# A change to a kernel

A Trainium2 kernel in raw Bass for eight cores. Each change is traced through the code before it is run; then its result is given, and at the end why.

## The inputs

From the reference program:

~~~python
kernel_name = 'mk_sandwich_d1_jaxref_4096_87aedc'
def setup_inputs(seed: int = 0):
    np.random.seed(seed)
    _w = jnp.asarray
    def _L0_attn_setup():
        import jax, jax.numpy as jnp
        import numpy as np
        BLOCK_H = 32
        BLOCK_W = 32
        N_FEAT = 4096
        K_FEAT = 4096
        key = jax.random.key(seed)
        k1, k2, k3 = jax.random.split(key, 3)
        data = jax.random.normal(k1, (4, 1024, K_FEAT), dtype=jnp.float32)
        weight = jax.random.normal(k2, (N_FEAT, K_FEAT), dtype=jnp.float32) * 0.02
        nb, kb = (N_FEAT // BLOCK_H, K_FEAT // BLOCK_W)
        block_pattern = jax.random.randint(k3, (nb, kb), 0, 2, dtype=jnp.int32)
        mask = jnp.repeat(jnp.repeat(block_pattern, BLOCK_H, axis=0), BLOCK_W, axis=1)
        return {'data': data, 'weight': weight, 'mask': mask}
    _L0_attn_in = _L0_attn_setup()
    def _L0_ffn_setup():
        import jax, jax.numpy as jnp
        import numpy as np
        N_EXPERTS = 28
        TOP_K = 2
        RANK = 8
        LORA_ALPHA = 16
        SCALING = LORA_ALPHA / RANK
        TEMP = 1.0
        key = jax.random.key(seed)
        ks = jax.random.split(key, 5)
        B, S, D_IN, D_OUT = (4, 2048, 4096, 4096)
        x = jax.random.normal(ks[0], (B, S, D_IN), dtype=jnp.float32)
        base_W = jax.random.normal(ks[1], (D_OUT, D_IN), dtype=jnp.float32) * (1.0 / np.sqrt(D_IN))
        gate_W = jax.random.normal(ks[2], (N_EXPERTS, D_IN), dtype=jnp.float32) * (1.0 / np.sqrt(D_IN))
        lora_A = jax.random.normal(ks[3], (N_EXPERTS, RANK, D_IN), dtype=jnp.float32) * (1.0 / np.sqrt(D_IN))
        lora_B = jax.random.normal(ks[4], (N_EXPERTS, D_OUT, RANK), dtype=jnp.float32) * 0.01
        return {'x': x, 'base_W': base_W, 'gate_W': gate_W, 'lora_A': lora_A, 'lora_B': lora_B}
    _L0_ffn_in = _L0_ffn_setup()
    _d = {
        "L0_attn_data": _L0_attn_in["data"],
        "L0_attn_weight": _L0_attn_in["weight"],
        "L0_attn_mask": _L0_attn_in["mask"],
        "L0_ffn_base_W": _L0_ffn_in["base_W"],
        "L0_ffn_gate_W": _L0_ffn_in["gate_W"],
        "L0_ffn_lora_A": _L0_ffn_in["lora_A"],
        "L0_ffn_lora_B": _L0_ffn_in["lora_B"],
    }
    _x0 = _d["L0_attn_data"]
    _d["L0_attn_data"] = jax.random.normal(jax.random.fold_in(jax.random.key(seed), 1), (1, 16384, 4096), dtype=_x0.dtype)
    del _x0
    return _d
~~~

## The kernel

This version passes the check below. Parts that the changes do not touch are left out, as marked.

~~~python
import numpy as np
import ml_dtypes
import concourse.bass as bass
import concourse.mybir as mybir
from concourse.bass_utils import run_bass_kernel_spmd
F32 = mybir.dt.float32
BF16 = mybir.dt.bfloat16
I32 = mybir.dt.int32
AF = mybir.ActivationFunctionType
ALU = mybir.AluOpType
AX = mybir.AxisListType
NEG_BIG = -1e30
EPS = 1e-5
RSQRT_SEED = 1597463007.0
D = 4096
T = 2048
NT = 16
KC = 32
SW = 512
NW = 256
NE = 28
R = 8
ER = NE * R
AGW = ER + NE
SCALING = 2.0
SLOT = 16 * SW
G0 = list(range(0, 8))
G1 = list(range(8, 16))
ALL = G0 + G1
BANKS = 8
class Job:
    def __init__(self, n0, nw, col, pieces, tiles, sub=4):
        self.n0 = n0
        self.nw = nw
        self.col = col
        self.pieces = pieces
        self.tiles = tiles
        self.subs = [tiles[i:i + sub] for i in range(0, len(tiles), sub)]
def jobs():
    a, b, n = [], [], 0
    for j in range(2):
        a.append(Job(j * NW, NW, j, [(n, 0, 32)], ALL))
        n += 1
    for w, tiles in ((1, ALL), (2, ALL), (3, ALL), (4, ALL), (5, G0), (6, G0),
                     (7, ALL), (6, G1), (5, G1)):
        a.append(Job(w * SW, SW, w + 1, [(n, 0, 16), (n + 1, 16, 32)], tiles))
        n += 2
    ag = [n]
    n += 1
    for w in range(7):
        b.append(Job(w * SW, SW, w, [(n, 0, 16), (n + 1, 16, 32)], G0))
        n += 2
    ag.append(n)
    n += 1
    b.append(Job(7 * SW, SW, 7, [(n, 0, 16), (n + 1, 16, 32)], ALL))
    n += 2
    for w in range(6, -1, -1):
        b.append(Job(w * SW, SW, w, [(n, 0, 16), (n + 1, 16, 32)], G1,
                     sub=1 if w == 0 else 4))
        n += 2
    return a, ag, b
JA, AG_ITEM, JB = jobs()
NCA = 9
NCB = 8
def steps():
    for t in range(4):
        yield "tp", None, [t]
        yield "a", JA[0], [t]
    for t in range(4):
        yield "a", JA[1], [t]
    for t in range(4, NT):
        yield "tp", None, [t]
        yield "a", JA[0], [t]
        yield "a", JA[1], [t]
    for job in JA[2:]:
        for sub in job.subs:
            yield "a", job, sub
    for t in G0:
        yield "h", 0, [t]
    for job in JB[:7]:
        for sub in job.subs:
            yield "b", job, sub
    for t in G1:
        yield "h", 1, [t]
    for job in JB[7:]:
        for sub in job.subs:
            yield "b", job, sub
class Count:
    def __init__(self):
        self.unit_free = []
        self.out_of = {}
        self.store_of = {}
        self.sub_done = {}
        self.item_free = {}
        self.jobs_out = {}
        ev = hu = m = first = 0
        for kind, job, tiles in steps():
            if kind == "tp":
                for _ in range(4):
                    ev += 1
                    self.unit_free.append(("ev", ev))
            elif kind == "h":
                hu += 1
                self.unit_free.append(("hu", hu))
                if tiles[0] in (G0[-1], G1[-1]):
                    self.item_free[AG_ITEM[job]] = ("hs", hu)
# ... lines 107 to 120 left out
CNT = Count()
# ... lines 122 to 129 left out
    ag = agf.reshape(KC, 128, AGW).transpose(1, 0, 2)
# ... lines 131 to 142 left out
def build(nc, io):
    x_ap, xp_ap, y_ap = io["x"], io["xp"], io["y"]
    wtn, wtw, mk, bw = io["wtn"], io["wtw"], io["mk"], io["bw"]
    ag, lb, id_ap = io["ag"], io["lb"], io["id"]
    stg = {"a": nc.dram_tensor("stga", [NT, 128, D], BF16).ap(),
           "b": nc.dram_tensor("stgb", [NT, 128, D], BF16).ap()}
    x1s = nc.dram_tensor("x1s", [NT, 128, D], BF16).ap()
    from contextlib import ExitStack
    st_ = ExitStack()
    sb = lambda name, shape, dt: st_.enter_context(nc.sbuf_tensor(name, shape, dt))
    sem = lambda name: st_.enter_context(nc.semaphore(name))
    pair = lambda n: [sem(n + "0"), sem(n + "1")]
    xT = sb("xT", [128, NT * D], BF16)
    ring = sb("ring", [128, 3 * SLOT], BF16)
    misc = sb("misc", [128, 12288], BF16)
    evs = sb("evs", [128, 2 * 1024], BF16)
    reg = sb("reg", [128, 4096], BF16)
    hfb = sb("hfb", [128, 512], BF16)
    ident = sb("ident", [128, 128], BF16)
    acol = sb("acol", [128, NT * NCA], F32)
    qcol = sb("qcol", [128, NT * NCA], F32)
    bm = sb("bm", [128, 128], F32)
    msum = sb("msum", [128, 128], F32)
    bst = sb("bst", [128, 48], F32)
    sst = sb("sst", [128, 576], F32)
    ps = [st_.enter_context(nc.psum_tensor(f"ps{i}", [128, 512], F32))
          for i in range(BANKS)]
    off = {}
    cur = 0
    for name, n in (("mv", 2), ("v1", 4), ("hv", 4), ("t4", 4), ("r0", NT),
                    ("nm0", NT), ("asum", 4), ("qsum", 4), ("mu", 4),
                    ("rA", NT), ("mrA", NT), ("r1", 1), ("rB", NT),
                    ("mrB", NT), ("lg", 4 * NE), ("m8", 32), ("i1", 8),
                    ("i2", 8), ("z1", NE), ("z2", NE), ("k1", 4 * NE),
                    ("k2", 4 * NE)):
        off[name] = cur
        cur += n
    assert cur <= 576
    gx = sb("gx", [128, 64], F32)
    goff = {"d": 0, "e": 4, "o": 8, "p1": 12, "p2": 16, "t": 20, "c1": 24,
            "c2": 28, "t3": 32}
    def S(name, i=0, n=1):
        return sst[:, off[name] + i:off[name] + i + n]
    def G(name, i=0, n=1):
        return gx[:, goff[name] + i:goff[name] + i + n]
    def slot(t):
        return xT[:, t * D:(t + 1) * D]
    def lhsT(t, k):
        return xT[:, t * D + k * 128:t * D + (k + 1) * 128]
    def slot3(t):
        return slot(t).rearrange("p (k z) -> p k z", k=KC, z=128)
    def wslot(item, n=SLOT):
        b = (item % 3) * SLOT
        return ring[:, b:b + n]
    def xset(t):
        return t % 2 if t < 12 else 0
    def xprev(t):
        return t - 2 if t < 12 else (10 if t == 12 else t - 1)
    def xuse(t):
        return t // 2 if t < 12 else t - 12 + 6
    def xf(t):
        if xset(t) == 0:
            return misc[:, 0:8192].bitcast(F32)
        return xT[:, 12 * D:14 * D].bitcast(F32)
    def xn(t):
        return misc[:, 8192:12288] if xset(t) == 0 else slot(14)
    hb = misc[:, 8192:12288]
    def xr(n):
        b = n % 4
        return misc[:, b * 2048:(b + 1) * 2048].bitcast(F32)
    def mpiece(q):
        return reg[:, (q % 2) * 2048:(q % 2 + 1) * 2048]
    def hbt(g):
        return reg[:, 0:2048] if g == 0 else misc[:, 0:2048]
    def lbt(j):
        return reg[:, 2048 + (j % 2) * 1024:2048 + (j % 2 + 1) * 1024]
    def fz(t):
        return slot(4 * (t % 2))
    def fx(t):
        return slot(4 * (t % 2) + 1)
    def fo(t):
        b = 4 * (t % 2) + 2
        return xT[:, b * D:(b + 2) * D].bitcast(F32)
    s_w = [sem(f"s_w{i}") for i in range(3)]
    s_m = pair("s_m"); s_lb = pair("s_lb"); s_x = pair("s_x")
    s_st = pair("s_st"); s_id = sem("s_id")
    s_y = [sem(f"s_y{i}") for i in range(2)]
    s_xr = [sem(f"s_xr{i}") for i in range(4)]
    s_x1w = pair("s_x1w"); s_hT = pair("s_hT"); s_hb = pair("s_hb")
    s_z = pair("s_z"); s_fx = pair("s_fx"); s_out = pair("s_out")
    c_tp = sem("c_tp"); c_mm = sem("c_mm"); c_hs = sem("c_hs")
    c_ra = sem("c_ra"); c_ev = sem("c_ev"); c_hu = sem("c_hu")
    c_xn = sem("c_xn"); c_r0 = sem("c_r0"); c_mr = sem("c_mr")
    c_wm = sem("c_wm"); c_v = sem("c_v"); c_x1 = sem("c_x1")
    c_h = sem("c_h"); c_hf = sem("c_hf"); c_d = sem("c_d")
    c_e = sem("c_e"); c_y = sem("c_y")
    free_sem = {"ev": c_ev, "hu": c_hu, "hs": c_hs, "ra": c_ra, "mm": c_mm}
    def wait_bank(eng, u):
        if u >= BANKS:
            what, n = CNT.unit_free[u - BANKS]
            eng.wait_ge(free_sem[what], n)
    def wait_store(eng, d):
        for e in (d, d - 1):
            if e >= 0:
                eng.wait_ge(s_st[e % 2], 16 * (e // 2 + 1))
    def wait_use(eng, pr, n):
        eng.wait_ge(pr[n % 2], 16 * (n // 2 + 1))
    NPIECE = 64
    with nc.Block() as block:
        @block.gpsimd
        def _(g):
            def mask_of(q0, n):
                for q in range(q0, q0 + n):
                    if q >= 2:
                        g.wait_ge(c_mr, q - 1)
                    g.dma_start(mpiece(q), mk[q // 8][:, (q % 8) * 2048:
                                                      (q % 8 + 1) * 2048]
                                ).then_inc(s_m[q % 2], 16)
            def weights(item, dst, src):
                if item >= 3:
                    what, n = CNT.item_free[item - 3]
                    g.wait_ge(free_sem[what], n)
                g.dma_start(dst, src).then_inc(s_w[item % 3], 16)
            def a_piece(job, h):
                item = job.pieces[h][0]
                if job.nw == NW:
                    src = wtn[job.n0 // NW]
                else:
                    src = wtw[job.n0 // SW - 1][h]
                weights(item, wslot(item), src)
            def b_job(j):
                job = JB[j]
                w = job.n0 // SW
                if j >= 2:
                    before = JB[j - 2]
                    g.wait_ge(c_mm, CNT.jobs_out["b", before.n0,
                                                 before.tiles[-1]])
                else:
                    g.wait_ge(c_mr, NPIECE)
                g.dma_start(lbt(j), lb[w]).then_inc(s_lb[j % 2], 16)
                for h in range(2):
                    item = job.pieces[h][0]
                    weights(item, wslot(item), bw[w][h])
            mask_of(0, 4)
            a_piece(JA[0], 0)
            mask_of(4, 4)
            a_piece(JA[1], 0)
            mask_of(8, 8)
            a_piece(JA[2], 0)
            made = 16
            for j in range(2, len(JA)):
                if made < NPIECE:
                    mask_of(made, 8)
                    made += 8
                a_piece(JA[j], 1)
                if j + 1 < len(JA):
                    a_piece(JA[j + 1], 0)
            weights(AG_ITEM[0], wslot(AG_ITEM[0], KC * AGW), ag)
            for j in range(7):
                b_job(j)
            weights(AG_ITEM[1], wslot(AG_ITEM[1], KC * AGW), ag)
            for j in range(7, len(JB)):
                b_job(j)
        @block.sync
        def _(sy):
            sy.dma_start(ident[:], id_ap).then_inc(s_id, 16)
            for t in range(NT):
                if t >= 2:
                    sy.wait_ge(c_xn, xprev(t) + 1)
                sy.dma_start(xf(t), xp_ap[t * 128:(t + 1) * 128, :]
                             ).then_inc(s_x[xset(t)], 16)
            def load_y(t):
                wait_store(sy, CNT.store_of["a", t])
                sy.dma_start(slot(t), stg["a"][t]).then_inc(s_y[t % 2], 16)
            def load_xr(t, c):
                n = t * 4 + c
                if n >= 4:
                    sy.wait_ge(c_x1, n - 3)
                sy.dma_start(xr(n), x_ap[t * 128:(t + 1) * 128,
                                         c * 1024:(c + 1) * 1024]
                             ).then_inc(s_xr[n % 4], 16)
            def between(tiles):
                for t in tiles[:2]:
                    load_y(t)
                for c in range(4):
                    load_xr(tiles[0], c)
                for t in tiles:
                    if t + 1 in tiles:
                        for c in range(4):
                            load_xr(t + 1, c)
                    sy.wait_ge(c_x1, 4 * (t + 1))
                    sy.dma_start(x1s[t], slot(t)).then_inc(s_x1w[t % 2], 16)
                    if t + 2 in tiles:
                        load_y(t + 2)
                    sy.wait_ge(c_h, t + 1)
                    wait_use(sy, s_x1w, t)
                    for q in range(2):
                        sy.dma_start(
                            slot3(t)[:, 16 * q:16 * (q + 1), :],
                            hb[:, 2048 * q:2048 * (q + 1)].rearrange(
                                "t (k z) -> t k z", k=16, z=128),
                            transpose=True).then_inc(s_hT[t % 2], 16)
            def gates(g, tiles):
                for t in tiles:
                    sy.wait_ge(c_hf, t + 1)
                    i = t % 8
                    sy.dma_start(
                        hbt(g).rearrange("p (k z) -> p k z", k=2, z=1024)[
                            :, :, i * 128:(i + 1) * 128],
                        hfb[:, (t % 2) * 256:(t % 2 + 1) * 256].rearrange(
                            "t (k z) -> t k z", k=2, z=128),
                        transpose=True).then_inc(s_hb[t % 2], 16)
            between(G0)
            gates(0, G0)
            between(G1)
            gates(1, G1)
            def load_final(t):
                if t == 0:
                    wait_store(sy, CNT.store_of["b", G0[-1]])
                wait_store(sy, CNT.store_of["b", t])
                if t >= 2:
                    sy.wait_ge(c_y, 2 * (t - 1))
                sy.dma_start(fz(t), stg["b"][t]).then_inc(s_z[t % 2], 16)
                sy.dma_start(fx(t), x1s[t]).then_inc(s_fx[t % 2], 16)
            load_final(0)
            load_final(1)
            for t in range(NT):
                for q in range(2):
                    sy.wait_ge(c_y, 2 * t + q + 1)
                    sy.dma_start(y_ap[t * 128:(t + 1) * 128,
                                      q * 2048:(q + 1) * 2048],
                                 fo(t)[:, q * 2048:(q + 1) * 2048]
                                 ).then_inc(s_out[t % 2], 16)
                if t + 2 < NT:
                    load_final(t + 2)
            sy.wait_ge(s_out[0], 32 * (NT // 2))
            sy.wait_ge(s_out[1], 32 * (NT // 2))
        @block.tensor
        def _(pe):
            u = 0
            hs = 0
            seen = set()
            def bank(n):
                return ps[n % BANKS]
            def piece_ready(kind, item):
                if item in seen:
                    return
                seen.add(item)
                if kind == "a":
                    pe.wait_ge(c_wm, item + 1)
                else:
                    pe.wait_ge(s_w[item % 3], 16 * (item // 3 + 1))
            def token_ready(kind, t):
                if (kind, t) in seen:
                    return
                seen.add((kind, t))
                if kind == "a":
                    pe.wait_ge(c_ev, tp_done[t])
                else:
                    pe.wait_ge(s_hT[t % 2], 32 * (t // 2 + 1))
            tp_done = {}
            n = 0
            for kind, job, tiles in steps():
                if kind == "tp":
                    n += 4
                    tp_done[tiles[0]] = n
                elif kind != "h":
                    n += len(tiles)
            for kind, job, tiles in steps():
                if kind == "tp":
                    t = tiles[0]
                    if t == 0:
                        pe.wait_ge(s_id, 16)
                    pe.wait_ge(c_xn, t + 1)
                    for q in range(4):
                        wait_bank(pe, u)
                        for k in range(8):
                            ins = pe.transpose(
                                bank(u)[:].bitcast(BF16)[:, k * 128:(k + 1) * 128],
                                xn(t)[:, (8 * q + k) * 128:(8 * q + k + 1) * 128],
                                ident[:])
                        ins.then_inc(c_tp, 1)
                        u += 1
                elif kind == "h":
                    t = tiles[0]
                    piece_ready("h", AG_ITEM[job])
                    token_ready("b", t)
                    wait_bank(pe, u)
                    w = wslot(AG_ITEM[job])
                    for k in range(KC):
                        ins = pe.matmul(bank(u)[:, 0:AGW], lhsT(t, k),
                                        w[:, k * AGW:(k + 1) * AGW],
                                        start=(k == 0), stop=(k == KC - 1))
                    ins.then_inc(c_hs, 1)
                    u += 1
                else:
# ... lines 439 to 441 left out
                    for h, (item, k0, k1) in enumerate(job.pieces):
                        last = h == len(job.pieces) - 1
                        piece_ready(kind, item)
                        w = wslot(item)
                        for i, t in enumerate(tiles):
                            b = bank(u + i)
                            if h == 0:
                                token_ready(kind, t)
                                wait_bank(pe, u + i)
                            for k in range(k0, k1):
                                ins = pe.matmul(
# ... lines 453 to 456 left out
                            if last and low:
                                wait_use(pe, s_lb, j)
                                if ("g", t) not in seen:
                                    seen.add(("g", t))
                                    pe.wait_ge(s_hb[t % 2], 16 * (t // 2 + 1))
                                for c in range(2):
                                    z = c * 1024 + (t % 8) * 128
                                    ins = pe.matmul(
# ... lines 465 to 467 left out
                            if last:
                                ins.then_inc(c_mm, 1)
                            elif tiles[-1] == job.tiles[-1] and t == tiles[-1]:
                                ins.then_inc(c_ra, 1)
                    u += len(tiles)
        @block.scalar
        def _(sc):
            u = 0
            tp = 0
            m = 0
            ev = 0
            for kind, job, tiles in steps():
                if kind == "tp":
                    t = tiles[0]
                    sc.wait_ge(c_r0, t + 1)
                    if t >= 2:
                        sc.wait_ge(c_tp, 4 * (xprev(t) + 1))
                    sc.activation(xn(t), xf(t), AF.Identity,
                                  bias=S("nm0", t), scale=S("r0", t)
                                  ).then_inc(c_xn, 1)
                    for q in range(4):
                        tp += 1
                        sc.wait_ge(c_tp, tp)
                        sc.activation(slot(t)[:, q * 1024:(q + 1) * 1024],
                                      ps[u % BANKS][:].bitcast(BF16), AF.Copy
                                      ).then_inc(c_ev, 1)
                        ev += 1
                        u += 1
                elif kind == "h":
                    t = tiles[0]
                    if t % 4 == 3:
                        sc.wait_ge(c_d, t // 4 + 1)
                        sc.activation(G("e", 0, 4), G("d", 0, 4), AF.Exp
                                      ).then_inc(c_e, 1)
                    u += 1
                else:
                    for t in tiles:
# ... lines 505 to 507 left out
                        m += 1
                        sc.wait_ge(c_mm, m)
                        if half == 0 and d >= 2:
                            wait_use(sc, s_st, d - 2)
                        e0 = (d % 2) * 1024 + half * 512
                        p = ps[u % BANKS][:, 0:job.nw]
                        sc.activation(evs[:, e0:e0 + job.nw], p, AF.Copy,
                                      accum_out=acol[:, col:col + 1])
                        sc.activation(p, p, AF.Square,
                                      accum_out=qcol[:, col:col + 1]
                                      ).then_inc(c_ev, 1)
                        ev += 1
                        u += 1
# ... lines 521 to 528 left out
                        else:
                            dst = stg[kind][first[1]:t + 1, :,
                                            job.n0:job.n0 + job.nw].transpose(
                                                [1, 0, 2])
                        sc.wait_ge(c_ev, ev)
                        sc.dma_start(dst, src).then_inc(s_st[d % 2], 16)
        @block.vector
        def _(v):
            nv = {"n": 0}
            def vf(ins):
                ins.then_inc(c_v, 1)
                nv["n"] += 1
            def vw():
                v.wait_ge(c_v, nv["n"])
            def rsqrt(out, n):
                vw()
                vf(v.tensor_scalar(S("hv", 0, n), S("v1", 0, n), -0.5, None,
                                   ALU.mult))
                vf(v.tensor_scalar(out.bitcast(I32), S("v1", 0, n).bitcast(I32),
                                   -0.5, RSQRT_SEED, ALU.mult, ALU.add))
                for _ in range(3):
                    vw()
                    vf(v.tensor_tensor(S("t4", 0, n), out, out, ALU.mult))
                    vw()
                    vf(v.tensor_tensor(S("t4", 0, n), S("t4", 0, n),
                                       S("hv", 0, n), ALU.mult))
                    vw()
                    vf(v.scalar_tensor_tensor(out, S("t4", 0, n), 1.5, out,
                                              ALU.add, ALU.mult))
            def mask_of(q0, n):
                for q in range(q0, q0 + n):
                    v.wait_ge(s_m[q % 2], 16 * (q // 2 + 1))
                    v.tensor_reduce(msum[:, 2 * q:2 * q + 2],
                                    mpiece(q).rearrange("p (b z) -> p b z",
                                                        b=2, z=1024),
                                    AX.X, ALU.add).then_inc(c_mr, 1)
                v.wait_ge(c_mr, q0 + n)
                vf(v.tensor_scalar(bm[:, 2 * q0:2 * (q0 + n)],
                                   msum[:, 2 * q0:2 * (q0 + n)], 0.0, None,
                                   ALU.is_gt))
            def masked(job, h):
                item, k0, k1 = job.pieces[h]
                w3 = wslot(item).rearrange("p (k n) -> p k n", k=k1 - k0,
                                           n=job.nw)
                vw()
                v.wait_ge(s_w[item % 3], 16 * (item // 3 + 1))
                nb = job.nw // 32
                for b in range(nb):
                    c = job.n0 // 32 + b
                    ins = v.tensor_scalar(w3[:, :, b * 32:(b + 1) * 32],
                                          w3[:, :, b * 32:(b + 1) * 32],
                                          bm[:, c:c + 1], None, ALU.mult)
                ins.then_inc(c_wm, 1)
            def token_stats(t):
                v.wait_ge(s_x[xset(t)], 16 * (xuse(t) + 1))
                for c in range(8):
                    vf(v.bn_stats(bst[:, 6 * c:6 * c + 6],
                                  xf(t)[:, 512 * c:512 * (c + 1)]))
                vw()
                vf(v.bn_aggr(S("mv", 0, 2), bst[:]))
                vw()
                vf(v.tensor_scalar(S("v1"), S("mv", 1), EPS, None, ALU.add))
                rsqrt(S("r0", t), 1)
                vw()
                v.scalar_tensor_tensor(S("nm0", t), S("mv", 0), -1.0,
                                       S("r0", t), ALU.mult, ALU.mult
                                       ).then_inc(c_r0, 1)
            def out_stats(kind, tiles, nc_, rname, mname):
                v.wait_ge(c_ev, CNT.sub_done[kind, tiles[-1]])
                t0 = tiles[0]
                a3 = acol[:, t0 * NCA:(t0 + 4) * NCA].rearrange(
                    "p (t c) -> p t c", t=4, c=NCA)[:, :, 0:nc_]
                q3 = qcol[:, t0 * NCA:(t0 + 4) * NCA].rearrange(
                    "p (t c) -> p t c", t=4, c=NCA)[:, :, 0:nc_]
                vf(v.tensor_reduce(S("asum", 0, 4), a3, AX.X, ALU.add))
                vf(v.tensor_reduce(S("qsum", 0, 4), q3, AX.X, ALU.add))
                vw()
                vf(v.tensor_scalar(S("mu", 0, 4), S("asum", 0, 4), 1.0 / D,
                                   None, ALU.mult))
                vw()
                vf(v.tensor_tensor(S("t4", 0, 4), S("mu", 0, 4),
                                   S("mu", 0, 4), ALU.mult))
                vw()
                vf(v.scalar_tensor_tensor(S("v1", 0, 4), S("qsum", 0, 4),
                                          1.0 / D, S("t4", 0, 4), ALU.mult,
                                          ALU.subtract))
                vw()
                vf(v.tensor_scalar(S("v1", 0, 4), S("v1", 0, 4), 0.0, EPS,
                                   ALU.max, ALU.add))
                rsqrt(S(rname, t0, 4), 4)
                vw()
                vf(v.tensor_tensor(S(mname, t0, 4), S("mu", 0, 4),
                                   S(rname, t0, 4), ALU.mult))
                vw()
            def between(t):
                if t % 4 == 0:
                    out_stats("a", list(range(t, t + 4)), NCA, "rA", "mrA")
                wait_use(v, s_y, t)
                y = slot(t)
                for c in range(4):
                    n = 4 * t + c
                    v.wait_ge(s_xr[n % 4], 16 * (n // 4 + 1))
                    vf(v.tensor_scalar(xr(n), xr(n), S("mrA", t), None,
                                       ALU.subtract))
                    vw()
                    yc = y[:, 1024 * c:1024 * (c + 1)]
                    v.scalar_tensor_tensor(yc, yc, S("rA", t), xr(n), ALU.mult,
                                           ALU.add).then_inc(c_x1, 1)
                    v.wait_ge(c_x1, n + 1)
                    for e in range(2):
                        vf(v.bn_stats(bst[:, 12 * c + 6 * e:12 * c + 6 * e + 6],
                                      yc[:, 512 * e:512 * (e + 1)]))
                vw()
                vf(v.bn_aggr(S("mv", 0, 2), bst[:]))
                vw()
                vf(v.tensor_scalar(S("v1"), S("mv", 1), EPS, None, ALU.add))
                rsqrt(S("r1"), 1)
                vw()
                if t >= 1:
                    v.wait_ge(s_hT[(t - 1) % 2], 32 * ((t - 1) // 2 + 1))
                v.tensor_scalar(hb, y, S("mv", 0), S("r1"), ALU.subtract,
                                ALU.mult).then_inc(c_h, 1)
            def unit_of_h():
                out, n = {}, 0
                for kind, job, tiles in steps():
                    if kind == "h":
                        out[tiles[0]] = n
                    n += 4 if kind == "tp" else len(tiles)
                return out
            hu = unit_of_h()
            def gates(tiles):
# ... lines 660 to 683 left out
                v.tensor_tensor(G("d", 0, 4).unsqueeze(2), m3[:, :, 1:2],
                                m3[:, :, 0:1], ALU.subtract).then_inc(c_d, 1)
                v.wait_ge(c_e, tiles[0] // 4 + 1)
                vf(v.tensor_scalar(G("o", 0, 4), G("e", 0, 4), 1.0, None,
# ... lines 688 to 702 left out
                for i, t in enumerate(tiles):
# ... lines 704 to 707 left out
                    vf(v.scalar_tensor_tensor(S("k1", i * NE, NE),
                                              S("k1", i * NE, NE), G("c1", i),
                                              S("k2", i * NE, NE), ALU.mult,
                                              ALU.add))
                    vw()
                    if t >= 2:
                        wait_use(v, s_hb, t - 2)
                    z = (t % 2) * 256
                    v.tensor_tensor(
                        hfb[:, z:z + ER].rearrange("p (e r) -> p e r", e=NE,
                                                   r=R),
                        p[:, 0:ER].rearrange("p (e r) -> p e r", e=NE, r=R),
                        S("k1", i * NE, NE).unsqueeze(2).to_broadcast(
                            [128, NE, R]),
                        ALU.mult).then_inc(c_hu, 1)
                    v.wait_ge(c_hu, t + 1)
                    vf(v.tensor_copy(hfb[:, z + ER:z + 256], G("t3", 0, 32)))
                    vw()
                    v.tensor_copy(G("o", 0, 1), G("p1", 0, 1)).then_inc(c_hf, 1)
            def final(t):
                if t % 4 == 0:
                    out_stats("b", list(range(t, t + 4)), NCB, "rB", "mrB")
                wait_use(v, s_fx, t)
                if t >= 2:
                    v.wait_ge(s_out[t % 2], 32 * (t // 2))
                for q in range(2):
                    r = slice(2048 * q, 2048 * (q + 1))
                    vf(v.tensor_scalar(fo(t)[:, r], fx(t)[:, r], S("mrB", t),
                                       None, ALU.subtract))
                    if q == 0:
                        wait_use(v, s_z, t)
                    vw()
                    v.scalar_tensor_tensor(fo(t)[:, r], fz(t)[:, r],
                                           S("rB", t), fo(t)[:, r], ALU.mult,
                                           ALU.add).then_inc(c_y, 1)
            vf(v.memset(S("i1", 0, 8), NEG_BIG))
            vf(v.memset(S("i2", 0, 8), NEG_BIG))
            vf(v.memset(gx[:], 0.0))
            token_stats(0)
            mask_of(0, 4)
            token_stats(1)
# ... lines 749 to 767 left out
                    made += 8
            masked(JA[8], 1)
            masked(JA[9], 0)
            for t in range(4):
                between(t)
            masked(JA[9], 1)
            between(4)
            masked(JA[10], 0)
            between(5)
            between(6)
            masked(JA[10], 1)
            between(7)
            gates(G0[0:4])
            gates(G0[4:8])
            for t in G1:
                between(t)
            gates(G1[0:4])
            gates(G1[4:8])
            for t in ALL:
                final(t)
    st_.close()
    return nc
def kernel(L0_attn_data, L0_attn_weight, L0_attn_mask, L0_ffn_base_W,
# ... lines 791 to 806 left out
    io["x"] = nc.dram_tensor("x", [T, D], F32, kind="ExternalInput").ap()
    io["xp"] = nc.dram_tensor("xp", [T, D], F32, kind="ExternalInput").ap()
    io["y"] = nc.dram_tensor("y", [T, D], F32, kind="ExternalOutput").ap()
    for nm, dt_ in (("wtn", F32), ("wtw", F32), ("mk", I32), ("bw", F32),
                    ("ag", F32), ("lb", F32), ("id", BF16)):
        io[nm] = nc.dram_tensor(nm, list(host[nm].shape), dt_,
# ... lines 813 to 824 left out
~~~

## The check

Each version is built for the chip and then run in the instruction-level simulator with its race detector on. The run must end, and the outputs must be finite and agree with the reference within bounds. A version can fail by a data race, a semaphore race, a deadlock, NaN or inf, wrong values, a read of memory that it has not written, or a refusal by the build. The simulator fills memory that was never written with NaN and refuses most reads of bytes that still belong to an earlier tile.

## Change 1, to the kernel above

~~~diff
--- before.py
+++ after.py
@@ -41,48 +41,66 @@
     for j in range(2):
         a.append(Job(j * NW, NW, j, [(n, 0, 32)], ALL))
         n += 1
-    for w, tiles in ((1, ALL), (2, ALL), (3, ALL), (4, ALL), (5, G0), (6, G0),
-                     (7, ALL), (6, G1), (5, G1)):
+    for w, tiles in ((1, ALL), (2, ALL), (3, ALL), (4, G0), (5, G0), (6, G0),
+                     (7, ALL), (6, G1), (5, G1), (4, G1)):
         a.append(Job(w * SW, SW, w + 1, [(n, 0, 16), (n + 1, 16, 32)], tiles))
         n += 2
     ag = [n]
     n += 1
-    for w in range(7):
-        b.append(Job(w * SW, SW, w, [(n, 0, 16), (n + 1, 16, 32)], G0))
-        n += 2
-    ag.append(n)
-    n += 1
-    b.append(Job(7 * SW, SW, 7, [(n, 0, 16), (n + 1, 16, 32)], ALL))
-    n += 2
-    for w in range(6, -1, -1):
-        b.append(Job(w * SW, SW, w, [(n, 0, 16), (n + 1, 16, 32)], G1,
-                     sub=1 if w == 0 else 4))
+    for w, tiles in ((0, G0), (1, G0), (2, G0), (3, ALL), (4, ALL), (5, ALL),
+                     (6, ALL), (7, ALL), (2, G1), (1, G1), (0, G1)):
+        if w == 3:
+            ag.append(n)
+            n += 1
+        b.append(Job(w * SW, SW, w, [(n, 0, 16), (n + 1, 16, 32)], tiles,
+                     sub=1 if (w, tiles) == (0, G1) else 4))
         n += 2
     return a, ag, b
 JA, AG_ITEM, JB = jobs()
 NCA = 9
 NCB = 8
+BEHIND = {2: [0], 3: [1], 4: [2], 5: [3, 4], 6: [5], 7: [6, 7]}
 def steps():
+    yield "tp", None, [0]
     for t in range(4):
-        yield "tp", None, [t]
+        yield "tp", None, [t + 1]
         yield "a", JA[0], [t]
     for t in range(4):
         yield "a", JA[1], [t]
     for t in range(4, NT):
-        yield "tp", None, [t]
+        if t + 1 < NT:
+            yield "tp", None, [t + 1]
         yield "a", JA[0], [t]
         yield "a", JA[1], [t]
-    for job in JA[2:]:
+    for job in JA[2:8]:
         for sub in job.subs:
             yield "a", job, sub
+    for sub in JA[8].subs[:2]:
+        yield "a", JA[8], sub
+    n = 0
+    for job in JA[8:]:
+        for sub in job.subs[-2:]:
+            yield "a", job, sub
+            for t in BEHIND.get(n, []):
+                yield "th", None, [t]
+            n += 1
     for t in G0:
         yield "h", 0, [t]
-    for job in JB[:7]:
-        for sub in job.subs:
+    n = 0
+    for job in JB[:4]:
+        for sub in job.subs[:2]:
+            if job is JB[0]:
+                yield "tg", None, sub
             yield "b", job, sub
+            for t in BEHIND.get(n, []):
+                yield "th", None, [t + 8]
+            n += 1
     for t in G1:
         yield "h", 1, [t]
-    for job in JB[7:]:
+    for sub in JB[3].subs[2:]:
+        yield "tg", None, sub
+        yield "b", JB[3], sub
+    for job in JB[4:]:
         for sub in job.subs:
             yield "b", job, sub
 class Count:
@@ -93,12 +111,19 @@
         self.sub_done = {}
         self.item_free = {}
         self.jobs_out = {}
+        self.rows_done = {}
         ev = hu = m = first = 0
         for kind, job, tiles in steps():
-            if kind == "tp":
+            if kind in ("tp", "th"):
                 for _ in range(4):
                     ev += 1
                     self.unit_free.append(("ev", ev))
+                self.rows_done[kind, tiles[0]] = ev
+            elif kind == "tg":
+                ev += 1
+                self.unit_free.append(("ev", ev))
+                for t in tiles:
+                    self.rows_done[kind, t] = ev
             elif kind == "h":
                 hu += 1
                 self.unit_free.append(("hu", hu))
@@ -157,27 +182,26 @@
     misc = sb("misc", [128, 12288], BF16)
     evs = sb("evs", [128, 2 * 1024], BF16)
     reg = sb("reg", [128, 4096], BF16)
-    hfb = sb("hfb", [128, 512], BF16)
     ident = sb("ident", [128, 128], BF16)
     acol = sb("acol", [128, NT * NCA], F32)
     qcol = sb("qcol", [128, NT * NCA], F32)
     bm = sb("bm", [128, 128], F32)
     msum = sb("msum", [128, 128], F32)
     bst = sb("bst", [128, 48], F32)
-    sst = sb("sst", [128, 576], F32)
+    sst = sb("sst", [128, 584], F32)
     ps = [st_.enter_context(nc.psum_tensor(f"ps{i}", [128, 512], F32))
           for i in range(BANKS)]
     off = {}
     cur = 0
-    for name, n in (("mv", 2), ("v1", 4), ("hv", 4), ("t4", 4), ("r0", NT),
+    for name, n in (("mv", 4), ("v1", 4), ("hv", 4), ("t4", 4), ("r0", NT),
                     ("nm0", NT), ("asum", 4), ("qsum", 4), ("mu", 4),
-                    ("rA", NT), ("mrA", NT), ("r1", 1), ("rB", NT),
+                    ("rA", NT), ("mrA", NT), ("r1", 2), ("rB", NT),
                     ("mrB", NT), ("lg", 4 * NE), ("m8", 32), ("i1", 8),
                     ("i2", 8), ("z1", NE), ("z2", NE), ("k1", 4 * NE),
                     ("k2", 4 * NE)):
         off[name] = cur
         cur += n
-    assert cur <= 576
+    assert cur <= 584
     gx = sb("gx", [128, 64], F32)
     goff = {"d": 0, "e": 4, "o": 8, "p1": 12, "p2": 16, "t": 20, "c1": 24,
             "c2": 28, "t3": 32}
@@ -206,9 +230,10 @@
         return xT[:, 12 * D:14 * D].bitcast(F32)
     def xn(t):
         return misc[:, 8192:12288] if xset(t) == 0 else slot(14)
-    hb = misc[:, 8192:12288]
+    NXR = 5
+    hfb = misc[:, 10240:12288]
     def xr(n):
-        b = n % 4
+        b = n % NXR
         return misc[:, b * 2048:(b + 1) * 2048].bitcast(F32)
     def mpiece(q):
         return reg[:, (q % 2) * 2048:(q % 2 + 1) * 2048]
@@ -227,14 +252,14 @@
     s_m = pair("s_m"); s_lb = pair("s_lb"); s_x = pair("s_x")
     s_st = pair("s_st"); s_id = sem("s_id")
     s_y = [sem(f"s_y{i}") for i in range(2)]
-    s_xr = [sem(f"s_xr{i}") for i in range(4)]
-    s_x1w = pair("s_x1w"); s_hT = pair("s_hT"); s_hb = pair("s_hb")
+    s_xr = [sem(f"s_xr{i}") for i in range(NXR)]
+    s_x1w = pair("s_x1w"); c_tg = sem("c_tg")
     s_z = pair("s_z"); s_fx = pair("s_fx"); s_out = pair("s_out")
     c_tp = sem("c_tp"); c_mm = sem("c_mm"); c_hs = sem("c_hs")
     c_ra = sem("c_ra"); c_ev = sem("c_ev"); c_hu = sem("c_hu")
     c_xn = sem("c_xn"); c_r0 = sem("c_r0"); c_mr = sem("c_mr")
     c_wm = sem("c_wm"); c_v = sem("c_v"); c_x1 = sem("c_x1")
-    c_h = sem("c_h"); c_hf = sem("c_hf"); c_d = sem("c_d")
+    c_h = sem("c_h"); c_d = sem("c_d")
     c_e = sem("c_e"); c_y = sem("c_y")
     free_sem = {"ev": c_ev, "hu": c_hu, "hs": c_hs, "ra": c_ra, "mm": c_mm}
     def wait_bank(eng, u):
@@ -298,10 +323,10 @@
                 if j + 1 < len(JA):
                     a_piece(JA[j + 1], 0)
             weights(AG_ITEM[0], wslot(AG_ITEM[0], KC * AGW), ag)
-            for j in range(7):
+            for j in range(3):
                 b_job(j)
             weights(AG_ITEM[1], wslot(AG_ITEM[1], KC * AGW), ag)
-            for j in range(7, len(JB)):
+            for j in range(3, len(JB)):
                 b_job(j)
         @block.sync
         def _(sy):
@@ -316,46 +341,27 @@
                 sy.dma_start(slot(t), stg["a"][t]).then_inc(s_y[t % 2], 16)
             def load_xr(t, c):
                 n = t * 4 + c
-                if n >= 4:
-                    sy.wait_ge(c_x1, n - 3)
+                if n >= NXR:
+                    sy.wait_ge(c_x1, n - NXR + 1)
                 sy.dma_start(xr(n), x_ap[t * 128:(t + 1) * 128,
                                          c * 1024:(c + 1) * 1024]
-                             ).then_inc(s_xr[n % 4], 16)
+                             ).then_inc(s_xr[n % NXR], 16)
             def between(tiles):
                 for t in tiles[:2]:
                     load_y(t)
-                for c in range(4):
-                    load_xr(tiles[0], c)
+                    if t == tiles[0]:
+                        for c in range(4):
+                            load_xr(t, c)
                 for t in tiles:
                     if t + 1 in tiles:
                         for c in range(4):
                             load_xr(t + 1, c)
+                    if t + 2 in tiles:
+                        load_y(t + 2)
                     sy.wait_ge(c_x1, 4 * (t + 1))
                     sy.dma_start(x1s[t], slot(t)).then_inc(s_x1w[t % 2], 16)
-                    if t + 2 in tiles:
-                        load_y(t + 2)
-                    sy.wait_ge(c_h, t + 1)
-                    wait_use(sy, s_x1w, t)
-                    for q in range(2):
-                        sy.dma_start(
-                            slot3(t)[:, 16 * q:16 * (q + 1), :],
-                            hb[:, 2048 * q:2048 * (q + 1)].rearrange(
-                                "t (k z) -> t k z", k=16, z=128),
-                            transpose=True).then_inc(s_hT[t % 2], 16)
-            def gates(g, tiles):
-                for t in tiles:
-                    sy.wait_ge(c_hf, t + 1)
-                    i = t % 8
-                    sy.dma_start(
-                        hbt(g).rearrange("p (k z) -> p k z", k=2, z=1024)[
-                            :, :, i * 128:(i + 1) * 128],
-                        hfb[:, (t % 2) * 256:(t % 2 + 1) * 256].rearrange(
-                            "t (k z) -> t k z", k=2, z=128),
-                        transpose=True).then_inc(s_hb[t % 2], 16)
             between(G0)
-            gates(0, G0)
             between(G1)
-            gates(1, G1)
             def load_final(t):
                 if t == 0:
                     wait_store(sy, CNT.store_of["b", G0[-1]])
@@ -396,30 +402,40 @@
                 if (kind, t) in seen:
                     return
                 seen.add((kind, t))
-                if kind == "a":
-                    pe.wait_ge(c_ev, tp_done[t])
-                else:
-                    pe.wait_ge(s_hT[t % 2], 32 * (t // 2 + 1))
-            tp_done = {}
-            n = 0
+                pe.wait_ge(c_ev, CNT.rows_done["tp" if kind == "a" else "th", t])
+            def turn_gated(n, tiles):
+                pe.wait_ge(c_hu, tiles[-1] + 1)
+                wait_bank(pe, n)
+                for i, t in enumerate(tiles):
+                    z8 = (t % 8) * 256
+                    for c in range(2):
+                        z = (c * 4 + i) * 128
+                        ins = pe.transpose(
+                            bank(n)[:].bitcast(BF16)[:, z:z + 128],
+                            hfb[:, z8 + c * 128:z8 + (c + 1) * 128],
+                            ident[:])
+                ins.then_inc(c_tg, 1)
+            gated = None
             for kind, job, tiles in steps():
-                if kind == "tp":
-                    n += 4
-                    tp_done[tiles[0]] = n
-                elif kind != "h":
-                    n += len(tiles)
-            for kind, job, tiles in steps():
-                if kind == "tp":
+                if kind == "tg":
+                    gated = (u, tiles)
+                    u += 1
+                elif kind in ("tp", "th"):
                     t = tiles[0]
-                    if t == 0:
-                        pe.wait_ge(s_id, 16)
-                    pe.wait_ge(c_xn, t + 1)
+                    if kind == "tp":
+                        if t == 0:
+                            pe.wait_ge(s_id, 16)
+                        pe.wait_ge(c_xn, t + 1)
+                        rows = xn(t)
+                    else:
+                        pe.wait_ge(c_h, t + 1)
+                        rows = slot(t)
                     for q in range(4):
                         wait_bank(pe, u)
                         for k in range(8):
                             ins = pe.transpose(
                                 bank(u)[:].bitcast(BF16)[:, k * 128:(k + 1) * 128],
-                                xn(t)[:, (8 * q + k) * 128:(8 * q + k + 1) * 128],
+                                rows[:, (8 * q + k) * 128:(8 * q + k + 1) * 128],
                                 ident[:])
                         ins.then_inc(c_tp, 1)
                         u += 1
@@ -443,6 +459,9 @@
                         last = h == len(job.pieces) - 1
                         piece_ready(kind, item)
                         w = wslot(item)
+                        if last and gated:
+                            turn_gated(*gated)
+                            gated = None
                         for i, t in enumerate(tiles):
                             b = bank(u + i)
                             if h == 0:
@@ -458,7 +477,7 @@
                                 wait_use(pe, s_lb, j)
                                 if ("g", t) not in seen:
                                     seen.add(("g", t))
-                                    pe.wait_ge(s_hb[t % 2], 16 * (t // 2 + 1))
+                                    pe.wait_ge(c_ev, CNT.rows_done["tg", t])
                                 for c in range(2):
                                     z = c * 1024 + (t % 8) * 128
                                     ins = pe.matmul(
@@ -476,15 +495,29 @@
             tp = 0
             m = 0
             ev = 0
+            def normalised(t):
+                sc.wait_ge(c_r0, t + 1)
+                if t >= 2:
+                    sc.wait_ge(c_tp, 4 * (xprev(t) + 1))
+                sc.activation(xn(t), xf(t), AF.Identity, bias=S("nm0", t),
+                              scale=S("r0", t)).then_inc(c_xn, 1)
+            normalised(0)
+            tg = 0
             for kind, job, tiles in steps():
-                if kind == "tp":
+                if kind == "tg":
+                    tg += 1
+                    sc.wait_ge(c_tg, tg)
+                    z = (tiles[0] % 8) * 128
+                    sc.activation(
+                        hbt(tiles[0] // 8).rearrange("p (k z) -> p k z", k=2,
+                                                     z=1024)[:, :, z:z + 512],
+                        ps[u % BANKS][:].bitcast(BF16).rearrange(
+                            "p (k z) -> p k z", k=2, z=512),
+                        AF.Copy).then_inc(c_ev, 1)
+                    ev += 1
+                    u += 1
+                elif kind in ("tp", "th"):
                     t = tiles[0]
-                    sc.wait_ge(c_r0, t + 1)
-                    if t >= 2:
-                        sc.wait_ge(c_tp, 4 * (xprev(t) + 1))
-                    sc.activation(xn(t), xf(t), AF.Identity,
-                                  bias=S("nm0", t), scale=S("r0", t)
-                                  ).then_inc(c_xn, 1)
                     for q in range(4):
                         tp += 1
                         sc.wait_ge(c_tp, tp)
@@ -493,6 +526,8 @@
                                       ).then_inc(c_ev, 1)
                         ev += 1
                         u += 1
+                    if kind == "tp" and t + 1 < NT:
+                        normalised(t + 1)
                 elif kind == "h":
                     t = tiles[0]
                     if t % 4 == 3:
@@ -627,7 +662,7 @@
                 y = slot(t)
                 for c in range(4):
                     n = 4 * t + c
-                    v.wait_ge(s_xr[n % 4], 16 * (n // 4 + 1))
+                    v.wait_ge(s_xr[n % NXR], 16 * (n // NXR + 1))
                     vf(v.tensor_scalar(xr(n), xr(n), S("mrA", t), None,
                                        ALU.subtract))
                     vw()
@@ -639,21 +674,24 @@
                         vf(v.bn_stats(bst[:, 12 * c + 6 * e:12 * c + 6 * e + 6],
                                       yc[:, 512 * e:512 * (e + 1)]))
                 vw()
-                vf(v.bn_aggr(S("mv", 0, 2), bst[:]))
-                vw()
-                vf(v.tensor_scalar(S("v1"), S("mv", 1), EPS, None, ALU.add))
-                rsqrt(S("r1"), 1)
-                vw()
-                if t >= 1:
-                    v.wait_ge(s_hT[(t - 1) % 2], 32 * ((t - 1) // 2 + 1))
-                v.tensor_scalar(hb, y, S("mv", 0), S("r1"), ALU.subtract,
+                vf(v.bn_aggr(S("mv", 2 * (t % 2), 2), bst[:]))
+                vw()
+                vf(v.tensor_scalar(S("v1"), S("mv", 2 * (t % 2) + 1), EPS, None,
+                                   ALU.add))
+                rsqrt(S("r1", t % 2), 1)
+                vw()
+            def rows(t):
+                wait_use(v, s_x1w, t)
+                v.tensor_scalar(slot(t), slot(t), S("mv", 2 * (t % 2)),
+                                S("r1", t % 2), ALU.subtract,
                                 ALU.mult).then_inc(c_h, 1)
             def unit_of_h():
                 out, n = {}, 0
                 for kind, job, tiles in steps():
                     if kind == "h":
                         out[tiles[0]] = n
-                    n += 4 if kind == "tp" else len(tiles)
+                    n += (4 if kind in ("tp", "th") else
+                          1 if kind == "tg" else len(tiles))
                 return out
             hu = unit_of_h()
             def gates(tiles):
@@ -710,9 +748,9 @@
                                               S("k2", i * NE, NE), ALU.mult,
                                               ALU.add))
                     vw()
-                    if t >= 2:
-                        wait_use(v, s_hb, t - 2)
-                    z = (t % 2) * 256
+                    if t >= 8:
+                        v.wait_ge(c_tg, t // 4 - 1)
+                    z = (t % 8) * 256
                     v.tensor_tensor(
                         hfb[:, z:z + ER].rearrange("p (e r) -> p e r", e=NE,
                                                    r=R),
@@ -720,10 +758,6 @@
                         S("k1", i * NE, NE).unsqueeze(2).to_broadcast(
                             [128, NE, R]),
                         ALU.mult).then_inc(c_hu, 1)
-                    v.wait_ge(c_hu, t + 1)
-                    vf(v.tensor_copy(hfb[:, z + ER:z + 256], G("t3", 0, 32)))
-                    vw()
-                    v.tensor_copy(G("o", 0, 1), G("p1", 0, 1)).then_inc(c_hf, 1)
             def final(t):
                 if t % 4 == 0:
                     out_stats("b", list(range(t, t + 4)), NCB, "rB", "mrB")
@@ -742,7 +776,6 @@
                                            ALU.add).then_inc(c_y, 1)
             vf(v.memset(S("i1", 0, 8), NEG_BIG))
             vf(v.memset(S("i2", 0, 8), NEG_BIG))
-            vf(v.memset(gx[:], 0.0))
             token_stats(0)
             mask_of(0, 4)
             token_stats(1)
@@ -768,19 +801,35 @@
                     made += 8
             masked(JA[8], 1)
             masked(JA[9], 0)
-            for t in range(4):
-                between(t)
+            between(0)
+            between(1)
+            rows(0)
             masked(JA[9], 1)
+            between(2)
+            rows(1)
+            masked(JA[10], 0)
+            between(3)
+            rows(2)
             between(4)
-            masked(JA[10], 0)
+            rows(3)
+            masked(JA[10], 1)
+            masked(JA[11], 0)
             between(5)
+            rows(4)
             between(6)
-            masked(JA[10], 1)
+            rows(5)
+            masked(JA[11], 1)
             between(7)
+            rows(6)
+            rows(7)
+            vf(v.memset(hfb, 0.0))
             gates(G0[0:4])
             gates(G0[4:8])
             for t in G1:
                 between(t)
+                if t > G1[0]:
+                    rows(t - 1)
+            rows(G1[-1])
             gates(G1[0:4])
             gates(G1[4:8])
             for t in ALL:
~~~

### Trace

1. The diff, in order.
- `jobs()`: w=4 is split into G0 and G1. JA has 12 jobs (items 0-21), and AG items are 22 and 29. JB has 11 jobs, with JB[3]..JB[7] over ALL.
- `steps()`: `tp` runs one tile ahead. New `th` (4 banks) and `tg` (1 bank) steps appear.
- `Count`: `rows_done` is added.
- SBUF: `hfb` moves to `misc[:, 10240:12288]`, `mv` becomes 4 wide, `r1` 2 wide, and `sst` 584.
- `xr` gets 5 buffers and `s_xr` 5 semaphores. `c_tg` is new; `s_hT`, `s_hb`, `c_hf` go.
- gpsimd: AG item 1 comes before b_job(3). Sync: DMA transposes are removed and `load_y(t+2)` is earlier.
- Tensor: `turn_gated`, and `th` from `slot(t)`. Scalar: `normalised`, and the `tg` evacuation.
- Vector: `rows(t)` in place, the `gx` memset dropped, a `hfb` memset added, a new order.

2. Space and offsets. `sst` grows by 32 bytes and the separate `hfb` frees 1024, so the total shrinks. Offsets sum to 16+32+12+32+2+32+112+32+16+56+224 = 566, within 584. `xr` covers 5*2048 = 10240 elements of `misc`, ending where `hfb` starts.

3. Early pipeline. The tp order is 0,1,2,3,4, then 5..15, each once. Can `normalised(t+1)` overwrite a live `xn`? For t+1=13, `xprev` is 12 and the wait is `c_tp` 52, which tp 12 has just supplied. For t+1=2 it needs 4, already met. PE waits `c_xn` t+2 before JA[0] of tile t; that count does not depend on JA[0] of tile t. The vector lines between token_stats(1) and masked(JA[8],1) are left out. Items 0, 1 and 2 need no freeing, so the printed lines form no cycle. Evacuation of tp 12 into slot 12 follows `normalised(11)`, the last reader of that alias.

4. The xr ring. Load n waits `c_x1 >= n-4`, the count after piece n-5, which had the same buffer. n=4 has no such wait and writes `misc[8192:10240]`, the old `xn`. It is issued after `load_y(0)`'s store wait, which follows all tp work. `s_xr[n % 5]` is consumed at n-5 before the next load on it, so no two loads on it are in flight.

5. Could `load_y(t+2)` meet the wait for tile t on shared `s_y`? `load_y(2)` follows load_xr n=7, which waits `c_x1 >= 3`; between(0) has then passed its `s_y[0]` wait. `load_y(7)` follows n=27 with `c_x1 >= 23`, inside between(5). `load_y(10)` follows n=39 with 35, inside between(8). The increments are separated from the waits.

6. `rows(t)` overwrites `slot(t)` while the x1s store may read it. `wait_use(v, s_x1w, t)` precedes it. Store t+2 needs between(t+2), which the vector queue has after rows(t): b0 b1 r0 b2 r1 ... b7 r6 r7, then b8, b9 r8, ... b15 r14, r15. So only store t can fill that count. `mv` and `r1` have two parities, and the same parity is rewritten in between(t+2), after rows(t). The final `vw()` of between(t) covers `r1`.

7. `th` transposes slot(t) back into itself. For q, PE reads columns 1024q..1024q+1023, increments `c_tp`, and scalar waits that count before writing exactly those columns. PE's later chunks are at other columns. The `c_tp` counts continue through `th` on both sides. `token_ready` waits the fourth `c_ev` count from `rows_done["th", t]`.

8. Cycle test on the new A tail. n=2 is JA[9] sub 0, n=3 sub 1, n=4,5 JA[10], n=6,7 JA[11]. JA[9] sub 0 needs masked(9,1), after rows(0); item 17 needs item 14 freed by JA[8]'s G1 work, which has no vector dependence. th 0 then has rows(0). Item 19 needs item 16, freed in JA[9] sub 1, which needs only th 0 ahead of it. Item 20 needs item 17, freed at the end of JA[9]. JA[10] sub 0 needs masked(10,1), after rows(3), and rows(3) needs only sync loads. Item 21 needs item 18, freed in JA[10] sub 1 behind th 2, whose rows(2) is earlier; masked(11,1) comes after rows(5). th 6 and 7 wait for rows(6) and rows(7), which need no PE work after JA[8]. Nothing circles.

9. B items. AG 29 goes to slot 2 when item 26 (JB[1]) is free; JB[3] has 30 and 31 in slots 0 and 1. PE runs JB[3] over G0, then h of G1 with 29, then JB[3] over G1. All three stay resident: 32 waits for 29's last h, and 33 waits for 30, whose `c_ra` fires at tile 15. `lbt(5)` waits JB[3] at tile 15. The free-count lines are partly left out; the printed increments agree with `tiles[-1] == job.tiles[-1]`.

10. Gates. With h at units U..U+7, tg is U+8 and JB[0] sub 0 takes U+9..U+12. Its first piece waits up to `c_hu` 5; scalar answers both `c_d` before tg, so this resolves. `turn_gated` waits `c_hu` 4 and bank U, transposes to columns (c*4+i)*128 ending at 1024, and increments `c_tg`. Scalar copies as k=2, z=512 into hbt at 0 or 512. Low matmuls read c*1024+(t%8)*128 after that `c_ev`. Sub 1's tg U+13 waits `c_hu` 6. `unit_of_h` counts 4, 1 and the tile number, the same as `Count`.

11. Who writes the pad `hfb[224:256]`? The memset before gates(G0), with a `vw` before `c_hu`; later writes touch only 0:224. Tiles 8-11 wait `c_tg` 1 and 12-15 wait 2, the readers of the same rows. Removing the `gx` memset removes the zeros of `t3`; its printed reader, the pad copy, is gone too. Lines 660-683 and 688-702 are left out and cannot be checked for another. hbt(1) in `misc[0:2048]` is written after `gates(G1[0:4])`, past the last xr use.

12. th of G1 behind JB: th 8 follows JB[1] sub 0 and needs rows(8), which the vector reaches after gates of G0. Those need only the h steps already issued. load_y(8) waits a store following JA[11].

13. Sync's own wait on `s_x1w` is gone; is the `x1s` read in load_final ordered? rows(t) waits that store, then `c_h`, PE, `c_mm`, scalar and `s_st` lead to load_final. Tile 7's last B store follows JB[7] over G0, the last reader of slots 0..7, hence `fz`, `fx` and `fo` are free.

14. Operands: PE reads SBUF and writes bf16 transposes in one bank, scalar reads PSUM to SBUF, and vector's in-place write uses one identical pattern. The Trainium skill's PSUM page says a `first_mm` or transpose clears bits only in its own bank; the open groups sit in other banks, so the tg transposes between pieces do no harm.

15. The riskiest access is the in-place `rows(t)` write against the x1s store, closed by `wait_use(v, s_x1w, t)`, followed by the hfb reuse, closed by `v.wait_ge(c_tg, t // 4 - 1)`. No printed line leaves a fault, and residual doubt is in the omitted gate and count lines. The forecast is a pass.

Verdict before the run: it passes the check (chance of passing: 85 in 100).

### Result

The version passed the check. It also gave the right result on a Trainium2 chip.

## Why change 1 passed

A near version deadlocked:

~~~text
DeadlockException: Deadlock detected!
simulate(): machine quiescent with 5 timeline(s) still parked — deadlock:
  Core 0: DVE waits for PE, PE waits for DVE.
  Core 0: DVE is stuck at I-15200 (EventSemaphore, just before kernel.py:753): c_tg (Sem122) is 0 and must be >= 1. PE I-6689 (Matmult, kernel.py:412) would add 1, but comes 27 instructions after I-6662, where PE is stuck; 3 more instructions would add to it.
  Core 0: PE is stuck at I-6662 (EventSemaphore, just before kernel.py:470): c_hu (Sem134) is 4 and must be >= 5. DVE I-15201 (TensorTensor, kernel.py:753) would add 1, but comes 1 instruction after I-15200, where DVE is stuck; 11 more instructions would add to it.
[cut]
~~~

From that version to this one:

~~~diff
--- before.py
+++ after.py
@@ -183,5 +183,4 @@
     evs = sb("evs", [128, 2 * 1024], BF16)
     reg = sb("reg", [128, 4096], BF16)
-    hfb = sb("hfb", [128, 1024], BF16)
     ident = sb("ident", [128, 128], BF16)
     acol = sb("acol", [128, NT * NCA], F32)
@@ -232,5 +231,6 @@
     def xn(t):
         return misc[:, 8192:12288] if xset(t) == 0 else slot(14)
-    NXR = 6
+    NXR = 5
+    hfb = misc[:, 10240:12288]
     def xr(n):
         b = n % NXR
@@ -407,10 +407,11 @@
                 pe.wait_ge(c_hu, tiles[-1] + 1)
                 wait_bank(pe, n)
-                for i in range(4):
+                for i, t in enumerate(tiles):
+                    z8 = (t % 8) * 256
                     for c in range(2):
                         z = (c * 4 + i) * 128
                         ins = pe.transpose(
                             bank(n)[:].bitcast(BF16)[:, z:z + 128],
-                            hfb[:, i * 256 + c * 128:i * 256 + (c + 1) * 128],
+                            hfb[:, z8 + c * 128:z8 + (c + 1) * 128],
                             ident[:])
                 ins.then_inc(c_tg, 1)
@@ -748,7 +749,7 @@
                                               ALU.add))
                     vw()
-                    if t >= 4:
-                        v.wait_ge(c_tg, t // 4)
-                    z = (t % 4) * 256
+                    if t >= 8:
+                        v.wait_ge(c_tg, t // 4 - 1)
+                    z = (t % 8) * 256
                     v.tensor_tensor(
                         hfb[:, z:z + ER].rearrange("p (e r) -> p e r", e=NE,
@@ -776,5 +777,4 @@
             vf(v.memset(S("i1", 0, 8), NEG_BIG))
             vf(v.memset(S("i2", 0, 8), NEG_BIG))
-            vf(v.memset(hfb[:], 0.0))
             token_stats(0)
             mask_of(0, 4)
@@ -823,4 +823,5 @@
             rows(6)
             rows(7)
+            vf(v.memset(hfb, 0.0))
             gates(G0[0:4])
             gates(G0[4:8])
~~~

The tightest point is the gate tiles 4-7 against the first `tg`. With h steps on units U..U+7 and `tg` on U+8, JB[0] sub 0 takes U+9..U+12. Its fourth tile reuses tile 4's bank, so `wait_bank` asks `c_hu` >= 5. `turn_gated` runs only when `last and gated`, behind that whole first piece, so `c_tg` cannot rise before tile 4 is gated.

This version lets tile 4 through: hfb has eight 256-column rows, `z = (t % 8) * 256`, and only `if t >= 8` waits, for `t // 4 - 1`. Tiles 8-11 need `c_tg` 1 and tiles 12-15 need 2; both turns were made in JB[0], before the G1 h steps.

The near version had a 1024-column hfb, four rows, with `if t >= 4: v.wait_ge(c_tg, t // 4)`. Its message shows both ends: DVE holds tile 4 at `c_tg` 0 wanting 1, PE stands at `c_hu` 4 wanting 5, and the instruction adding to `c_tg` lies 27 behind PE's. The larger hfb fits in `misc[:, 10240:12288]` because `NXR = 5` ends `xr` at 10240. The deciding rule, in-order queues with each wait ahead of the other's increment, comes from code and message.

The trace in hindsight. The forecast was right. Step 10 computed the bank wait `c_hu` 5, and step 11 gave the `c_tg` counts 1 and 2 from tile 8. Neither said that tile 4 must not wait on `c_tg`, the real deadlock risk.

Step 8, "need no PE work after JA[8]": `masked(JA[11], 1)` precedes `rows(6)` and needs item 21, hence item 18, freed in JA[10] sub 1. Also "rows(3) needs only sync loads": `between(4)` waits `c_ev`, and `masked(JA[10], 0)` needs item 18's load. Step 10, "waits c_hu 6": that is the bank wait; `turn_gated` also waits 8.

Steps 3, 9 and 11 leaned on left-out lines. The simulator run settles their deadlock and stale-data doubts.

To carry over. When a reuse wait is added or moved on a small staging buffer, list what the releasing engine must pass before its increment, PSUM bank waits included, and check that none needs the work being held. Here the turn sits behind the next job's first piece, which needs tile 4 gated, so four rows of staging were too few; this version stages all eight gated tiles.
